# A change to a kernel

A Trainium2 kernel in raw Bass. Each change is traced through the code before it is run; then its result is given, and at the end why.

## The inputs

From the reference program:

~~~python
kernel_name = 'mk_decoder_preln_d1_seqx_r8_5bf762'
~~~

The reference program's inputs, by name, type and shape:

~~~text
x: float32 [32, 128, 128]
ctx_1024: float32 [32, 128, 128]
fside_Bx16xSxS2_0: float32 [32, 16, 128, 128]
fside_SxS2_0: float32 [128, 128]
mask_BxS2_bf0: bool [32, 128]
L0_attn_Wq: float32 [128, 128]
L0_attn_Wk: float32 [128, 128]
L0_attn_Wv: float32 [128, 128]
L0_attn_Wf: float32 [128, 256]
L0_attn_g_norm_w: float32 [32]
L0_attn_Wo: float32 [128, 128]
L0_xattn_Wq: float32 [128, 128]
L0_xattn_bq: float32 [128]
L0_xattn_Wk: float32 [128, 128]
L0_xattn_bk: float32 [128]
L0_xattn_Wv: float32 [128, 128]
L0_xattn_bv: float32 [128]
L0_xattn_Wo: float32 [128, 128]
L0_xattn_bo: float32 [128]
L0_ffn_wi: float32 [512, 128]
L0_ffn_bi: float32 [512]
L0_ffn_wo: float32 [128, 512]
L0_ffn_bo: float32 [128]
L0_ffn_lora_A: float32 [8, 16, 128]
L0_ffn_lora_B: float32 [8, 512, 16]
L0_ffn_gate_w: float32 [8, 128]
L0_ffn_gate_b: float32 [8]
~~~

## The kernel

This version passes the check below. Parts that the changes do not touch are left out, as marked.

~~~python
import concourse.bass as bass
from concourse import mybir
from contextlib import ExitStack
B, T, D = 32, 128, 128
GH, GK, GM = 4, 32, 64
XH, XD = 16, 8
XG = 4
NI = XH // XG
F, E, R = 512, 8, 16
FC = F // 128
PAIRS = B // 2
GROUP = 4
GROUPS = B // GROUP
# ... lines 14 to 27 left out
def decoder(nc, x, ctx_in, fside, amask, kmask, g_wq, g_wk, g_wv, g_wf, g_norm, g_wo,
            x_wq, x_bq, x_wk, x_bk, x_wv, x_bv, x_wo, x_bo,
            wi, bi, wo, bo, lora_a, lora_b, gate_w, gate_b, out):
    fp32, fp32r, u8 = mybir.dt.float32, mybir.dt.float32r, mybir.dt.uint8
    ALU, ACT, AX = mybir.AluOpType, mybir.ActivationFunctionType, mybir.AxisListType
    stack = ExitStack()
    with stack:
        def sb(name, shape, dt=fp32):
            return stack.enter_context(nc.sbuf_tensor(name, shape, dt))
        def sem(name):
            return stack.enter_context(nc.semaphore(name))
        X = sb("X", [128, B, D])
        ident = sb("ident", [128, 128])
        ones = sb("ones", [128, 128])
# ... lines 42 to 49 left out
        g_wo_raw = sb("g_wo_raw", [128, 128])
        g_wo_sb = sb("g_wo_sb", [128, 128])
        g_norm_col = sb("g_norm_col", [128, 1])
# ... lines 53 to 60 left out
        x_wT = sb("x_wT", [128, 4, 128])
        bq_raw = sb("bq_raw", [128, 1])
        bq_col = sb("bq_col", [128, 1])
        bk_col = sb("bk_col", [128, 1])
        bv_col = sb("bv_col", [128, 1])
        bv_wide = sb("bv_wide", [128, 128])
        bo_row = sb("bo_row", [1, 128])
        x_bias = sb("x_bias", [128, 128])
        in_head = sb("in_head", [128, XH])
        k_mask = sb("k_mask", [128, XG])
        half_mask = sb("half_mask", [128, 128])
        amask_sb = sb("amask_sb", [128, 128])
        kmask_sb = sb("kmask_sb", [128, B * 128], u8)
        la_raw = sb("la_raw", [128, 128])
        gw_raw = sb("gw_raw", [E, 128])
        woT = sb("woT", [128, FC, 128])
        laT = sb("laT", [128, 128])
        gwT = sb("gwT", [128, E])
        bi_col = sb("bi_col", [128, FC])
        neg_bi = sb("neg_bi", [128, FC])
        fbo_row = sb("fbo_row", [1, 128])
        twos = sb("twos", [1, 128])
        f_bias = sb("f_bias", [128, 128])
        gb_sb = sb("gb_sb", [128, E])
# ... lines 85 to 91 stand in the diff
        xs = sb("xs", [128, 2, 2, NT], fp32r)
        um = sb("um", [128, 2, 2, 2, NT], fp32r)
        wi_s = sb("wi_s", [128, 2, F], fp32r)
        lb_s = sb("lb_s", [128, 2, F], fp32r)
        SHARED = 20736
        shared = sb("shared", [128, SHARED])
        at = [0]
        def carve(shape):
# ... lines 100 to 102 left out
            part = shared[:, at[0]:at[0] + n]
            at[0] += n
            assert at[0] <= SHARED
            names = "abcde"[:len(shape) - 1]
            if len(names) == 1:
# ... lines 108 to 117 stand in the diff
        s_const = sem("constants_made")
        s_passed = sem("waits_passed")
        s_cstep = sem("constant_step")
        s_wT = sem("weights_transposed")
        s_wcopy = sem("transposed_weights_copied")
# ... lines 123 to 160 stand in the diff
            ins.then_inc(s_cstep, 1)
            pool.wait_ge(s_cstep, pool_steps[0])
        def fill(pool, *tiles):
            for tile, value in tiles:
                pool_step(pool, nc.gpsimd.memset(tile[:], value))
# ... lines 166 to 171 left out
        def setup_identity(pool):
            fill(pool, (minus_half, -0.5), (minus_one, -1.0), (slot_eps, GK * EPS), (eps_tile, EPS), (ident, 0.0))
            keep(pool, ident, ALU.not_equal, 0, [[-1, 128]], 1, other=1.0)
            pool.sem_inc(s_ident, 1)
        def setup_slot_masks(pool):
            fill(pool, (tri_centred, 1.0 / GATE_DIV), (head_mask, 1.0), (mask_a, -float(GK) ** -0.5), (mask_b, -1.0))
            for m in (tri_centred, mask_a, mask_b):
                keep(pool, m, ALU.is_ge, 0, [[1, 128]], -1)
            pool_step(pool, nc.gpsimd.tensor_scalar(tri_centred[0:T // 2, :], tri_centred[0:T // 2, :], -1.0 / GATE_DIV, None,
                                                    ALU.add))
            for g in range(2):
                rows = head_mask[64 * g:64 * g + 64, :]
# ... lines 184 to 189 stand in the diff
            in_block(pool, in_head, XH, XD)
            pool.sem_inc(s_const, 1)
        def turn_weights(pieces):
            for place, weight, unit in pieces:
                last = nc.tensor.transpose(place, weight, unit)
            last.then_inc(s_wT, 1)
        def setup_tensor_0(pe):
            pe.wait_ge(s_xw, XW)
            turn_weights((bank(6)[:, 128 * i:128 * i + 128], x_w_raw[:, i, :], ident[:]) for i in range(4))
# ... lines 199 to 253 stand in the diff
        qbd = carve([128, 2, 2, 2, 128])
        Ep = carve([128, 2, 2, 256])
        sp_ = carve([128, 2, 2, 256])
        spT = carve([128, 2, 2, 2, 128])
        vS = carve([128, 2, 2, 128])
        Am = carve([128, 2 * GH, 128])
        lg = carve([128, 2 * GH, GM])
        mx = carve([128, 2 * GH])
        rs = carve([128, 2, 2 * GH])
        pp = carve([128, 2, 256])
        ppT = carve([128, 2, 2, 2, 128])
        Bm = carve([128, 2 * GH, 128])
        un = carve([128, 2, 256])
        sq = carve([128, 256])
        ss = carve([128, 2 * GH])
        rt = carve([128, 2 * GH])
        rr = carve([128, 2 * GH])
        ss2 = carve([128, 2 * GH])
        on = carve([128, 2 * GH, GK])
# ... lines 273 to 278 left out
        G = {n: sem("g_" + n) for n in (
# ... lines 280 to 283 left out
        def bc(ap, n):
            return ap[:, None, :].broadcast_to([128, n, ap.shape[1]])
        def inner(ap, n):
            return ap[:, :, None].broadcast_to([128, ap.shape[1], n])
        def gsa_tensor(pe, t, par, gate, turn, intra, mix, finish, ahead, weigh=None):
            def x_turned():
# ... lines 290 to 292 left out
                for b in range(2):
                    last = nc.tensor.transpose(bank(2)[:, 128 * b:128 * b + 128], xn[:, b, :], ident[:])
# ... lines 295 to 317 left out
            def s_turned():
# ... lines 319 to 322 left out
                for b in range(2):
                    for c in range(2):
                        i = 2 * b + c
                        last = nc.tensor.transpose(bank(2)[:, 128 * i:128 * i + 128], sp_[:, q, b, 128 * c:128 * c + 128], ident[:])
# ... lines 327 to 337 left out
            def slot_logits():
                p, q = t - 2, par
                need(pe, G["am"], p + 1)
                for b in range(2):
                    for h in range(GH):
# ... lines 343 to 345 left out
            def weights_turned():
# ... lines 347 to 349 left out
                for b in range(2):
                    for c in range(2):
                        i = 2 * b + c
                        last = nc.tensor.transpose(bank(7)[:, 128 * i:128 * i + 128], pp[:, b, 128 * c:128 * c + 128], ident[:])
# ... lines 354 to 366 left out
            def outputs():
# ... lines 368 to 370 left out
                for b in range(2):
                    for h in range(GH):
                        last = nc.tensor.matmul(bank(6)[:, 128 * b + GK * h:128 * b + GK * h + GK], Bm[:, 4 * (h % 2) + 2 * b + h // 2, :],
# ... lines 374 to 419 left out
        def gsa_scalar(act, t, par, gate, turn, intra, mix, finish, ahead, weigh=None):
            def x_turned():
                need(act, G["xTp"], t + 1)
                need(act, G["vp"], t - 1)
                nc.scalar.copy(xT[:, par, :, :], bank(2)[:, 0:256].rearrange("p (b t) -> p b t", b=2)).then_inc(G["xT"], 1)
# ... lines 425 to 452 left out
            def values():
# ... lines 454 to 456 left out
                nc.scalar.copy(vS[:, q, :, :], bank(3)[:, 0:256].rearrange("p (b v) -> p b v", b=2)).then_inc(G["v"], 1)
            def s_turned():
# ... lines 459 to 461 left out
                nc.scalar.copy(spT[:, q, :, :, :].rearrange("p b c t -> p (b c t)"), bank(2)).then_inc(G["sT"], 1)
# ... lines 463 to 465 left out
            def weights_turned():
# ... lines 467 to 469 left out
                nc.scalar.copy(ppT[:, q, :, :, :].rearrange("p b c t -> p (b c t)"), bank(7)).then_inc(G["ppT"], 1)
            def outputs():
# ... lines 472 to 474 left out
                nc.scalar.copy(un[:, q, :], bank(6)[:, 0:256]).then_inc(G["un"], 1)
            def outputs_turned():
# ... lines 477 to 479 left out
                nc.scalar.copy(onT[:].rearrange("p b t -> p (b t)"), bank(2)[:, 0:256]).then_inc(G["onT"], 1)
# ... lines 481 to 508 left out
        def gsa_stats(dve, p):
            need(dve, G["aggr"], 2 * p)
            for b in range(2):
                nc.vector.bn_stats(stats[:, b, :], X[:, 2 * p + b, :]).then_inc(G["stats"], 1)
# ... lines 513 to 516 left out
        def gsa_vector(dve, t, par, gate, turn, intra, mix, finish, ahead, sums=None, squares=None):
            def log_sigmoid():
# ... lines 519 to 522 left out
                nc.vector.scalar_tensor_tensor(LS[:].rearrange("p b n -> p (b n)"),
                                               banks[:, 0:2, :].rearrange("p b n -> p (b n)"), 0.0,
                                               wk[:].rearrange("p b n -> p (b n)"), ALU.min, ALU.subtract).then_inc(G["ls"], 1)
            def silu():
# ... lines 527 to 529 left out
                nc.vector.tensor_tensor(qkT[:, q, :, :, :].rearrange("p w b t -> p (w b t)"), bank(0), sg[:],
                                        ALU.mult).then_inc(G["silu"], 1)
            def slots():
# ... lines 533 to 536 left out
                nc.vector.scalar_tensor_tensor(sp_[:, q, :, :].rearrange("p b m -> p (b m)"),
                                               dec[:].rearrange("p b m -> p (b m)"), 1.0, bank(3),
                                               ALU.subtract, ALU.mult).then_inc(G["s"], 1)
            def causal_attention():
# ... lines 541 to 543 left out
                nc.vector.tensor_tensor(Am[:], banks[:, 4:6, :].rearrange("p a (h t) -> p (a h) t", t=128),
                                        bc(mask_a[:], 2 * GH), ALU.mult).then_inc(G["am"], 1)
            def slot_logits():
# ... lines 547 to 549 left out
                nc.vector.tensor_tensor(lgp, lgp, Ep[:, q, :, :].rearrange("p b (h m) -> p (b h) m", m=GM), ALU.mult).then_inc(G["lgts"], 1)
            def slot_maxima():
# ... lines 552 to 554 left out
                nc.vector.tensor_reduce(mx[:], lgp, AX.X, ALU.max).then_inc(G["mx"], 1)
                need(dve, G["mx"], p + 1)
                need(dve, G["pp"], p)
                nc.vector.tensor_tensor(lg[:], lgp, inner(mx[:], GM), ALU.subtract).then_inc(G["shift"], 1)
            def slot_sums():
                p, q = t - 2, par
                need(dve, G["p"], p + 1)
                nc.vector.tensor_reduce(rs[:, q, :], lg[:], AX.X, ALU.add).then_inc(G["sum"], 1)
            def causal_mix():
# ... lines 564 to 566 left out
                nc.vector.tensor_tensor(Bm[:], banks[:, 6:8, :].rearrange("p a (h t) -> p (a h) t", t=128),
                                        bc(mask_b[:], 2 * GH), ALU.mult).then_inc(G["bm"], 1)
            def mean_squares():
# ... lines 570 to 572 left out
                nc.vector.tensor_reduce(ss[:], sq[:].rearrange("p (h v) -> p h v", v=GK), AX.X, ALU.add).then_inc(G["ss"], 1)
            def add_to_stream():
# ... lines 575 to 577 left out
                nc.vector.tensor_tensor(x1, bank(3)[:, 0:256].rearrange("p (b d) -> p b d", b=2), x1, ALU.add).then_inc(G["x1"], 1)
# ... lines 579 to 601 left out
        def gsa_rstd(pool, p):
# ... lines 603 to 605 left out
            nc.gpsimd.tensor_tensor(lower[:, 0:2], meanvar[:, 0:2, 0], minus_one[:, 0:2], ALU.mult).then_inc(G["lower"], 1)
            nc.gpsimd.tensor_tensor(vareps[:, 0:2], meanvar[:, 0:2, 1], eps_tile[:, 0:2], ALU.add).then_inc(G["vareps"], 1)
# ... lines 608 to 612 left out
            nc.gpsimd.tensor_tensor(neg_mean[:, 0:2], lower[:, 0:2], rstd[:, 0:2], ALU.mult).then_inc(G["neg"], 1)
        def gsa_pool(pool, t, par, gate, turn, intra, mix, finish, ahead, norms=None):
            def heads_apart():
# ... lines 616 to 620 left out
                nc.gpsimd.tensor_tensor(qbd[:, q, :, :, :], queries, heads, ALU.mult).then_inc(G["qbd"], 1)
            def squares():
# ... lines 623 to 625 left out
                nc.gpsimd.tensor_tensor(sq[:], un[:, q, :], un[:, q, :], ALU.mult).then_inc(G["sq"], 1)
            def floors():
# ... lines 628 to 630 left out
                nc.gpsimd.tensor_tensor(rt[:], rs[:, q, :], rs[:, q, :], ALU.mult).then_inc(G["rt"], 1)
                need(pool, G["rt"], p + 1)
                nc.gpsimd.tensor_tensor(rt[:], rt[:], slot_eps[:, 0:2 * GH], ALU.mult).then_inc(G["rt1"], 1)
            def root():
# ... lines 635 to 638 left out
                nc.gpsimd.tensor_tensor(ss2[:], rt[:], ss[:], ALU.add).then_inc(G["rt2"], 1)
                need(pool, G["rt2"], p + 1)
                need(pool, G["on"], p)
                nc.gpsimd.tensor_tensor(rr[:], ss2[:], minus_half[:, 0:2 * GH], ALU.pow).then_inc(G["r"], 1)
            def outputs_normalised():
# ... lines 644 to 646 left out
                nc.gpsimd.tensor_tensor(on[:], un[:, q, :].rearrange("p (h v) -> p h v", v=GK), inner(rr[:], GK),
                                        ALU.mult).then_inc(G["on"], 1)
            def slot_weights():
# ... lines 650 to 652 left out
                nc.gpsimd.tensor_tensor(pp[:].rearrange("p b m -> p (b m)"), lg[:].rearrange("p h m -> p (h m)"),
                                        Ep[:, q, :, :].rearrange("p b m -> p (b m)"), ALU.mult).then_inc(G["pp"], 1)
# ... lines 655 to 668 left out
        def gsa_peeled(tick, t):
            tick(t, t % 2, *(0 <= t - k < PAIRS for k in (0, 1, 2, 3, 4, -1)))
# ... lines 671 to 694 left out
        C = {n: sem("c_" + n) for n in (
            "stats", "aggr", "vareps", "rstd", "xn", "xbias", "Tp", "T", "qkp", "q", "k", "kbd", "cm", "fm",
            "sc", "tt", "ex", "rc", "rx", "Rp", "RT", "pt", "ptD", "ptA", "pv", "oT", "yv", "v", "x2")}
        s_ctx = [sem(f"c_ctx_loaded{i}") for i in range(2)]
        s_fs = [sem(f"c_fside_loaded{i}") for i in range(2)]
# ... lines 700 to 705 left out
        def x_masks(dve, k):
            need(dve, C["fm"], k)
            km = kmask_sb[:, bass.ds(k * T, T)]
            nc.vector.scalar_tensor_tensor(cm[:], km, -3.0e38, half_mask[:], ALU.mult, ALU.add).then_inc(C["cm"], 1)
        def x_biases(pool, k, m, q):
# ... lines 711 to 713 left out
            nc.gpsimd.tensor_tensor(fm[:, q, :, :], fs[:, q, :, :], bc(cm[:], XH), ALU.add).then_inc(C["fm"], 1)
        def x_tensor(pe, m, q, norm, project, scores, attend, finish):
# ... lines 716 to 727 left out
            def inputs_turned():
# ... lines 729 to 735 left out
                nc.tensor.transpose(bank(0)[:, 128:256], ctxb[:, q, :], ident[:]).then_inc(C["Tp"], 1)
            def reciprocals_turned():
                need(pe, C["rx"], n)
                need(pe, C["oT"], n - 1)
                nc.tensor.transpose(bank(7)[:, 0:128], rx[:].rearrange("p h d -> p (h d)"), ident[:]).then_inc(C["Rp"], 1)
            def queries_keys():
                need(pe, C["T"], n + 3)
                nc.tensor.matmul(bank(0)[:, 0:128], x_wT[:, 0, :], xT2[:], start=True, stop=True)
                nc.tensor.matmul(bank(0)[:, 128:256], x_wT[:, 1, :], cT[:, q, :], start=True, stop=True).then_inc(C["qkp"], 1)
# ... lines 745 to 795 left out
        def x_scalar(act, m, q, norm, project, scores, attend, finish):
# ... lines 797 to 804 left out
            def inputs_turned():
# ... lines 806 to 808 left out
                nc.scalar.copy(cT[:, q, :], bank(0)[:, 128:256]).then_inc(C["T"], 1)
            def queries_keys():
                need(act, C["qkp"], n + 3)
                need(act, C["sc"], 4 * n + 4)
                nc.scalar.activation(qx[:, q, :], bank(0)[:, 0:128], ACT.Identity, bias=bq_col[:],
                                     scale=0.5 * float(XD) ** -0.5).then_inc(C["q"], 1)
                need(act, C["kbd"], n + 2)
                nc.scalar.activation(kx[:], bank(0)[:, 128:256], ACT.Identity, bias=bk_col[:]).then_inc(C["k"], 1)
            def reciprocals_turned():
                need(act, C["Rp"], n)
                need(act, C["oT"], n - 1)
                nc.scalar.copy(RT[:], bank(7)[:, 0:128]).then_inc(C["RT"], 1)
            def weights_turned():
                need(act, C["pt"], 4 * n + 4)
                need(act, C["pv"], n - 1)
                nc.scalar.copy(PTs[:, q, 3, :], bank(3)).then_inc(C["ptA"], 1)
# ... lines 825 to 843 left out
        def x_vector(dve, m, q, norm, project, scores, attend, finish):
# ... lines 845 to 864 left out
            def normalise():
                need(dve, C["rstd"], n + 4)
                need(dve, C["Tp"], n + 3)
                nc.vector.tensor_scalar(xn2[:], x_row(m, q, 3), meanvar[:, 0, 0:1], rstd[:, 0:1],
                                        ALU.subtract, ALU.mult).then_inc(C["xn"], 1)
            def outputs():
                need(dve, C["pv"], n)
                need(dve, C["yv"], n + 1)
                nc.vector.tensor_tensor(oTs[:], bank(7)[:, 0:128], RT[:], ALU.mult).then_inc(C["oT"], 1)
# ... lines 874 to 880 left out
            def reciprocals_spread():
                need(dve, C["rc"], n + 1)
                need(dve, C["Rp"], n)
                nc.vector.tensor_copy(rx[:], inner(rc[:], XD)).then_inc(C["rx"], 1)
            def add_to_stream():
                need(dve, C["yv"], n + 2)
                need(dve, C["xbias"], n)
                nc.vector.tensor_tensor(x_row(m, q, -1), bank(0)[:, 0:128], x_row(m, q, -1), ALU.add).then_inc(C["x2"], 1)
            def values():
                need(dve, C["yv"], n + 2)
                need(dve, C["pv"], n)
                dst = vp[:, o, :].rearrange("p (i j w) -> p i j w", i=NI, j=XG)[:, :, :, 0:XD]
                nc.vector.tensor_copy(dst, bank(0)[:, 128:256].rearrange("p (i j d) -> p i j d", i=NI, j=XG)).then_inc(C["v"], 1)
# ... lines 894 to 923 left out
        def x_pool(pool, m, q, norm, project, scores, attend, finish):
            n = 2 * m + q
            def output_bias():
                need(pool, C["xn"], n + 3)
                nc.gpsimd.tensor_tensor(x_row(m, q, 2), x_row(m, q, 2), x_bias[:], ALU.add).then_inc(C["xbias"], 1)
            def roots():
                need(pool, C["aggr"], n + 4)
                need(pool, C["rstd"], n + 3)
                nc.gpsimd.tensor_tensor(vareps[:, 0:1], meanvar[:, 0, 1:2], eps_tile[:, 0:1], ALU.add).then_inc(C["vareps"], 1)
# ... lines 933 to 935 left out
            def keys_apart():
                need(pool, C["k"], n + 3)
                need(pool, C["sc"], 4 * n + 4)
                nc.gpsimd.tensor_tensor(kbd[:, q, :, :], bc(kx[:], XG), inner(k_mask[:], 128), ALU.mult).then_inc(C["kbd"], 1)
# ... lines 940 to 958 left out
        def x_loads(sp):
            def load(m, q):
                n = 2 * m + q
                need(sp, C["Tp"], n - 1)
                sp.dma_start(ctxb[:, q, :], ctx_in[bass.ds(n, 1)].rearrange("o s d -> (o s) d")).then_inc(s_ctx[q], 16)
                need(sp, C["fm"], n - 1)
                bias = fside[bass.ds(n, 1)].rearrange("o h t s -> (o t) h s")
                for half in range(2):
                    rows = slice(64 * half, 64 * half + 64)
                    sp.dma_start(fs[rows, q, :, :], bias[rows, :, :]).then_inc(s_fs[q], 16)
# ... lines 969 to 995 left out
        M = {n: sem("f_" + n) for n in (
# ... lines 997 to 1000 left out
        s_out = [sem(f"stored{i}") for i in range(2)]
        def f_tensor(pe, m, q, norm, route, expert):
# ... lines 1003 to 1016 left out
            def lora_inner():
                need(pe, M["xT"], t + 1)
                nc.tensor.matmul(bank(1), laT[:], xT3[:, q, :], start=True, stop=True).then_inc(M["up"], 1)
# ... lines 1020 to 1032 left out
            def first(c):
# ... lines 1034 to 1037 left out
                product(bank(2 + c % 2), lb_s[:, :, 128 * c:128 * c + 128], um[:, o, 0, :, :], False, True).then_inc(M["i1"], 1)
# ... lines 1039 to 1071 left out
        def f_scalar(act, m, q, norm, route, expert):
            t = 2 * m + q
            p = t - 1
            def relu(c):
                need(act, M["i1"], FC * p + c + 1)
                need(act, M["h"], FC * (p - 1) + c + 1)
                nc.scalar.activation(r1[:, c, :], bank(2 + c % 2), ACT.Relu, bias=bi_col[:, c:c + 1]).then_inc(M["r1"], 1)
            def x_turned():
                need(act, M["Tp"], t + 1)
                need(act, M["x_low"], t - 1)
                nc.scalar.copy(xT3[:, q, :], bank(1)).then_inc(M["xT"], 1)
            def x_high():
                need(act, M["xT"], t + 1)
                need(act, M["i1"], FC * (t - 1))
                nc.scalar.copy(xs[:, q, HIGH, :], xT3[:, q, :]).then_inc(M["x_high"], 1)
            def lora_inner():
                need(act, M["up"], t + 1)
                need(act, M["u_low"], t)
                nc.scalar.copy(uT[:], bank(1)).then_inc(M["uT"], 1)
                need(act, M["uT"], t + 1)
                need(act, M["um"], t)
                nc.scalar.copy(us[:, HIGH, :], uT[:]).then_inc(M["u_high"], 1)
# ... lines 1094 to 1111 left out
        def f_vector(dve, m, q, norm, route, expert):
# ... lines 1113 to 1120 left out
            def statistics():
                need(dve, M["aggr"], GROUP * (t + 1))
                src = x3(1)
                for b in range(GROUP):
                    nc.vector.bn_stats(stats[:, b, :], src[:, b, :]).then_inc(M["stats"], 1)
# ... lines 1126 to 1129 left out
            def normalise():
                need(dve, M["rstd"], t + 2)
                need(dve, M["Tp"], t + 1)
                src = x3(1)
# ... lines 1134 to 1143 left out
            def ranks():
# ... lines 1145 to 1155 left out
                step(nc.vector.tensor_reduce(rank[:], beats[:].rearrange("p b e j -> p (b e) j"), AX.X, ALU.add), "rank")
            def choices():
                need(dve, M["rank"], t + 1)
                need(dve, M["hp"], t)
                wide = inner(rank[:], R)
                h0 = hot[:, 0, :, :].rearrange("p b (e r) -> p (b e) r", r=R)
                h1 = hot[:, 1, :, :].rearrange("p b (e r) -> p (b e) r", r=R)
                step(nc.vector.tensor_scalar(h0, wide, 0.0, None, ALU.is_equal), "hot1")
                nc.vector.scalar_tensor_tensor(h1, wide, 1.0, h0, ALU.is_equal, ALU.subtract).then_inc(M["hot"], 1)
            def gates():
                step(nc.vector.tensor_scalar(top[:], rank[:], 2.0, None, ALU.is_lt), "top")
                step(nc.vector.tensor_tensor(top[:], top[:], ex[:].rearrange("p b e -> p (b e)"), ALU.mult), "et")
                nc.vector.tensor_reduce(num[:], top[:].rearrange("p (b e) -> p b e", e=E), AX.X, ALU.add).then_inc(M["num"], 1)
                step(nc.vector.tensor_reduce(den[:], ex[:], AX.X, ALU.add), "den")
# ... lines 1170 to 1173 left out
                nc.vector.tensor_tensor(vs[:, q, :], num[:], rden[:], ALU.mult).then_inc(M["vs"], 1)
            def chosen_inner():
                need(dve, M["hp"], t + 1)
                need(dve, M["u_low"], t + 1)
                need(dve, M["i2"], FC * (t - 1))
                for w in range(2):
                    for part in (HIGH, LOW):
                        last = nc.vector.tensor_tensor(um[:, q, w, part, :], bank(5 + w), us[:, part, :], ALU.mult)
                last.then_inc(M["um"], 1)
            def hidden(c):
                need(dve, M["i2"], FC * p + c + 1)
                need(dve, M["y"], p)
                nc.vector.scalar_tensor_tensor(hT[:, c, :], bank(2 + c % 2), neg_bi[:, c:c + 1], r1[:, c, :],
                                               ALU.max, ALU.add).then_inc(M["h"], 1)
            def add_to_stream():
# ... lines 1189 to 1192 left out
                for b in range(GROUP):
                    last = nc.vector.scalar_tensor_tensor(y3[:, o, b, :], bank(7)[:, 128 * b:128 * b + 128], vs[:, o, b:b + 1],
                                                          old[:, b, :], ALU.mult, ALU.add)
# ... lines 1196 to 1218 left out
        def f_pool(pool, m, q, norm, route, expert):
            t = 2 * m + q
            def roots():
                need(pool, M["aggr"], GROUP * (t + 2))
                need(pool, M["rstd"], t + 1)
                nc.gpsimd.tensor_tensor(vareps[:], meanvar[:, :, 1], eps_tile[:, 0:GROUP], ALU.add).then_inc(M["vareps"], 1)
# ... lines 1225 to 1227 left out
            def x_low():
                need(pool, M["x_high"], t + 1)
                nc.gpsimd.tensor_tensor(xs[:, q, LOW, :], xT3[:, q, :], xs[:, q, HIGH, :], ALU.subtract).then_inc(M["x_low"], 1)
            def u_low():
                need(pool, M["u_high"], t + 1)
                nc.gpsimd.tensor_tensor(us[:, LOW, :], uT[:], us[:, HIGH, :], ALU.subtract).then_inc(M["u_low"], 1)
            def output_bias():
                need(pool, M["vs"], t + 1)
                need(pool, M["added"], t)
                nc.gpsimd.tensor_tensor(gated_bias[:], bc(f_bias[:], GROUP), inner(vs[:, q, :], 128), ALU.mult).then_inc(M["bias"], 1)
                need(pool, M["bias"], t + 1)
                x3 = X[:, bass.ds(GROUP * t, GROUP), :]
                nc.gpsimd.tensor_tensor(x3, x3, gated_bias[:], ALU.add).then_inc(M["added"], 1)
# ... lines 1241 to 1253 left out
        def f_stores(sp):
            for q in range(2):
                sp.sem_inc(s_out[q], 16)
            with sp.Fori(0, GROUPS // 2, 1) as m:
                for q in range(2):
                    g = 2 * m + q
                    sp.wait_ge(M["out"], g + 1)
                    sp.dma_start(out_d[:, bass.ds(GROUP * g, GROUP), :], y3[:, q, :, :]).then_inc(s_out[q], 16)
            for q in range(2):
                sp.wait_ge(s_out[q], 16 * (GROUPS // 2 + 1))
        blk = stack.enter_context(nc.Block())
        @blk.sync
        def _(sp):
            setup_sync(sp)
            x_loads(sp)
            f_stores(sp)
        @blk.gpsimd
        def _(pool):
            gsa = lambda *a: gsa_pool(pool, *a)
            cross = lambda *a: x_pool(pool, *a)
            experts = lambda *a: f_pool(pool, *a)
            setup_identity(pool)
# ... lines 1276 to 1281 stand in the diff
            x_biases(pool, 0, 0, 0)
            gsa_loop(pool, gsa)
            gsa_peeled(gsa, PAIRS - 2)
            x_biases(pool, 1, 0, 1)
            gsa_peeled(gsa, PAIRS - 1)
            pool.wait_ge(G["xn"], PAIRS)
            x_peeled(cross, -3)
# ... lines 1289 to 1295 stand in the diff
            gsa(PAIRS + 1, 1, False, False, True, True, False, False, False)
            x_peeled(cross, -1)
            gsa(PAIRS + 1, 1, False, False, False, False, False, False, True)
            gsa(PAIRS + 2, 0, False, False, False, True, False, False, False)
# ... lines 1300 to 1303 left out
            for n in range(B - 4, B - 2):
                x_peeled(cross, n)
            pool.wait_ge(C["xn"], B)
            f_peeled(experts, -1)
            for n in range(B - 2, B):
                x_peeled(cross, n)
            f_peeled(experts, 0)
            x_peeled(cross, B)
            f_peeled(experts, 1)
            f_loop(pool, experts)
            for t in range(GROUPS - 2, GROUPS + 1):
                f_peeled(experts, t)
        @blk.scalar
        def _(act):
# ... lines 1318 to 1338 stand in the diff
            x_peeled(cross, -2)
            gsa(PAIRS + 1, 1, False, False, True, True, True, False, False)
            x_peeled(cross, -1)
            gsa(PAIRS + 1, 1, False, False, False, False, False, False, True)
            gsa(PAIRS + 2, 0, False, False, False, True, False, False)
            x_peeled(cross, 0)
            gsa(PAIRS + 2, 0, False, False, False, False, True, False)
            x_peeled(cross, 1)
            gsa_peeled(gsa, PAIRS + 3)
# ... lines 1348 to 1354 stand in the diff
                x_peeled(cross, n)
            f_peeled(experts, 0)
            x_peeled(cross, B)
            f_peeled(experts, 1)
# ... lines 1359 to 1361 left out
        @blk.vector
        def _(dve):
            gsa = lambda *a: gsa_vector(dve, *a)
            cross = lambda *a: x_vector(dve, *a)
# ... lines 1366 to 1380 stand in the diff
            x_masks(dve, 0)
            gsa_loop(dve, gsa)
            x_masks(dve, 1)
            for t in range(PAIRS - 2, PAIRS):
                gsa_peeled(gsa, t)
# ... lines 1386 to 1388 left out
            gsa_peeled(gsa, PAIRS)
# ... lines 1390 to 1397 left out
            gsa_peeled(gsa, PAIRS + 3)
            dve.wait_ge(G["x1"], PAIRS)
            x_loop(dve, cross)
            for n in range(B - 4, B - 2):
                x_peeled(cross, n)
            dve.wait_ge(C["xn"], B)
            dve.wait_ge(C["x2"], 2 * GROUP)
            f_peeled(experts, -1)
            for n in range(B - 2, B):
                x_peeled(cross, n)
            f_peeled(experts, 0)
            x_peeled(cross, B)
            dve.wait_ge(C["x2"], B)
# ... lines 1411 to 1413 left out
                f_peeled(experts, t)
        @blk.tensor
        def _(pe):
            gsa = lambda *a: gsa_tensor(pe, *a)
            cross = lambda *a: x_tensor(pe, *a)
            experts = lambda *a: f_tensor(pe, *a)
            pe.wait_ge(s_ident, 1)
# ... lines 1421 to 1433 stand in the diff
            gsa_loop(pe, gsa)
            for t in range(PAIRS - 2, PAIRS + 1):
                gsa_peeled(gsa, t)
            pe.wait_ge(G["silu"], PAIRS)
# ... lines 1438 to 1455 left out
            gsa_peeled(gsa, PAIRS + 3)
            pe.wait_ge(G["x1"], PAIRS)
            x_loop(pe, cross)
            for n in range(B - 4, B - 2):
                x_peeled(cross, n)
            f_peeled(experts, -1)
            for n in range(B - 2, B):
                x_peeled(cross, n)
            pe.wait_ge(C["tt"], 4 * B)
            f_peeled(experts, 0)
            x_peeled(cross, B)
            pe.wait_ge(C["x2"], B)
# ... lines 1468 to 1475 left out
def kernel(**inputs):
# ... lines 1477 to 1486 left out
    out = nc.dram_tensor("out_dram", (B, T, D), _mybir.dt.float32, kind="ExternalOutput").ap()
# ... lines 1488 to 1490 left out
~~~

## The check

Each version is built for the chip and then run in the instruction-level simulator with its race detector on. The run must end, and the outputs must be finite and agree with the reference within bounds. A version can fail by a data race, a semaphore race, a deadlock, NaN or inf, wrong values, a read of memory that it has not written, or a refusal by the build. The simulator fills memory that was never written with NaN and refuses most reads of bytes that still belong to an earlier tile.

## Change 1, to the kernel above

~~~diff
--- before.py
+++ after.py
@@ -85,7 +85,7 @@
         before = sb("before", [128, E, E])
         P = sb("c_P", [128, 2, XH, 128])
         spare = P[:].rearrange("p q (n c) t -> p (q n) c t", c=FC)
-        x_w_raw, wi_raw, lb_raw, wo_raw, bi_wide = (spare[:, k, :, :] for k in range(5))
+        x_w_raw, wi_raw, lb_raw, wo_raw, bi_wide, lb_in = (spare[:, k, :, :] for k in range(6))
         HIGH, LOW = 0, 1
         PASSES = ((HIGH, HIGH), (HIGH, LOW), (LOW, HIGH))
         NT = GROUP * 128
@@ -108,10 +108,13 @@
                 return part
             return part.rearrange(f"p ({' '.join(names)}) -> p {' '.join(names)}", **dict(zip(names, shape[1:])))
         banks = stack.enter_context(nc.psum_tensor("banks", [128, 8, 512], fp32))
-        s_x = [sem(f"x_loaded{i}") for i in range(4)]
+        s_x = [sem(f"x_loaded{i}") for i in range(6)]
         s_gw = sem("slot_weights_loaded")
+        s_go = sem("slot_output_weights_loaded")
         s_xw = sem("cross_weights_loaded")
         s_fw = sem("expert_weights_loaded")
+        s_lb = sem("lora_b_ordered")
+        s_small = sem("small_weights_loaded")
         s_km = sem("key_mask_loaded")
         s_ident = sem("identity_made")
         s_masks = sem("slot_masks_made")
@@ -123,38 +126,43 @@
         s_dconst = sem("vector_constants_made")
         x_d = x.rearrange("b t d -> t b d")
         out_d = out.rearrange("b t d -> t b d")
-        XC = B // 4
+        X_PARTS = ((0, 2), (2, 4), (4, 8), (8, 16), (16, 24), (24, 32))
         def bank(i):
             return banks[:, i, :]
+        def x_part(sp, i):
+            lo, hi = X_PARTS[i]
+            sp.dma_start(X[:, lo:hi, :], x_d[:, lo:hi, :]).then_inc(s_x[i], 16)
         def setup_sync(sp):
-            sp.dma_start(X[:, 0:XC, :], x_d[:, 0:XC, :]).then_inc(s_x[0], 16)
+            x_part(sp, 0)
             for src, lo in ((g_wq, 0), (g_wk, 128), (g_wf, 256)):
                 sp.dma_start(g_wqkf[:, lo:lo + src.shape[1]], src).then_inc(s_gw, 16)
             sp.dma_start(g_wv_sb[:], g_wv).then_inc(s_gw, 16)
-            sp.dma_start(g_wo_raw[:], g_wo).then_inc(s_gw, 16)
-            for h in range(GH):
-                sp.dma_start(g_norm_col[GK * h:GK * h + GK, :], g_norm[:, None]).then_inc(s_gw, 16)
-            for i, w in enumerate((x_wq, x_wk, x_wv, x_wo)):
-                sp.dma_start(x_w_raw[:, i, :], w).then_inc(s_xw, 16)
-            for dst, src in ((bq_raw, x_bq), (bk_col, x_bk), (bv_col, x_bv)):
-                sp.dma_start(dst[:], src[:, None]).then_inc(s_xw, 16)
-            sp.dma_start(bo_row[:], x_bo[None, :]).then_inc(s_xw, 16)
-            sp.dma_start(amask_sb[:], amask).then_inc(s_xw, 16)
+            x_part(sp, 1)
             sp.dma_start(wi_raw, wi.rearrange("(c p) d -> p c d", p=128)).then_inc(s_fw, 16)
+            sp.dma_start(lb_in.rearrange("p c k -> p (c k)").rearrange("p (e n) -> p e n", e=E),
+                         lora_b.rearrange("e (p c) r -> p e (c r)", c=FC)).then_inc(s_fw, 16)
             sp.dma_start(wo_raw, wo.rearrange("d (c f) -> d c f", c=FC)).then_inc(s_fw, 16)
-            for c in range(FC):
-                sp.dma_start(lb_raw[:, c, :].rearrange("p (e r) -> p e r", r=R),
-                             lora_b[:, c * 128:(c + 1) * 128, :].rearrange("e p r -> p e r")).then_inc(s_fw, 16)
             sp.dma_start(la_raw[:], lora_a.rearrange("e r d -> (e r) d")).then_inc(s_fw, 16)
             sp.dma_start(gw_raw[:], gate_w).then_inc(s_fw, 16)
             for c in range(FC):
-                sp.dma_start(bi_col[:, c:c + 1], bi[c * 128:(c + 1) * 128, None]).then_inc(s_fw, 16)
-            sp.dma_start(fbo_row[:], bo[None, :]).then_inc(s_fw, 16)
-            sp.dma_start(gb_sb[:], gate_b[None, :].broadcast_to([128, E])).then_inc(s_fw, 16)
-            for c in range(1, 4):
-                sp.dma_start(X[:, c * XC:(c + 1) * XC, :], x_d[:, c * XC:(c + 1) * XC, :]).then_inc(s_x[c], 16)
+                sp.dma_start(bi_col[:, c:c + 1], bi[c * 128:(c + 1) * 128, None]).then_inc(s_small, 16)
+            sp.dma_start(fbo_row[:], bo[None, :]).then_inc(s_small, 16)
+            sp.dma_start(gb_sb[:], gate_b[None, :].broadcast_to([128, E])).then_inc(s_small, 16)
+            x_part(sp, 2)
+            sp.dma_start(g_wo_raw[:], g_wo).then_inc(s_go, 16)
+            for h in range(GH):
+                sp.dma_start(g_norm_col[GK * h:GK * h + GK, :], g_norm[:, None]).then_inc(s_go, 16)
+            for i in range(3, 6):
+                x_part(sp, i)
             sp.dma_start(kmask_sb[:], kmask.rearrange("b s -> (b s)")[None, :].broadcast_to([128, B * 128])).then_inc(s_km, 16)
-        GW, XW, FW = 16 * 9, 16 * 9, 16 * (2 + FC + 2 + FC + 2)
+        def setup_loads(act):
+            for i, w in enumerate((x_wq, x_wk, x_wv, x_wo)):
+                act.dma_start(x_w_raw[:, i, :], w).then_inc(s_xw, 16)
+            for dst, src in ((bq_raw, x_bq), (bk_col, x_bk), (bv_col, x_bv)):
+                act.dma_start(dst[:], src[:, None]).then_inc(s_xw, 16)
+            act.dma_start(bo_row[:], x_bo[None, :]).then_inc(s_xw, 16)
+            act.dma_start(amask_sb[:], amask).then_inc(s_xw, 16)
+        GW, GO, XW, FW, SMALL = 16 * 4, 16 * 5, 16 * 9, 16 * 5, 16 * (FC + 2)
         pool_steps = [0]
         def pool_step(pool, ins):
             pool_steps[0] += 1
@@ -184,6 +192,10 @@
                 keep(pool, rows, ALU.is_ge, 0, [[-GK, 2]], 1)
                 keep(pool, rows, ALU.is_ge, GK - 1, [[GK, 2]], -1)
             pool.sem_inc(s_masks, 1)
+        def setup_lora(pool):
+            pool.wait_ge(s_fw, FW)
+            nc.gpsimd.tensor_copy(lb_raw.rearrange("p c (e r) -> p c e r", r=R),
+                                  lb_in.rearrange("p c k -> p (c k)").rearrange("p (e c r) -> p c e r", e=E, c=FC)).then_inc(s_lb, 1)
         def setup_constants(pool):
             fill(pool, (ones, 1.0), (twos, 2.0), (vp, 0.0), (in_head, 1.0), (before, 1.0))
             keep(pool, before, ALU.is_gt, 0, [[1, E], [-1, E]], 0)
@@ -199,55 +211,54 @@
         def setup_tensor_1(pe):
             pe.wait_ge(s_fw, FW)
             turn_weights((bank(7)[:, 128 * c:128 * c + 128], wi_raw[:, c, :], ident[:]) for c in range(FC))
-            pe.wait_ge(s_wcopy, 1)
-            turn_weights((bank(6)[:, 128 * c:128 * c + 128], wo_raw[:, c, :], ident[:]) for c in range(FC))
-            turn_weights((bank(4)[:, 128 * c:128 * c + 128], lb_raw[:, c, :], ident[:]) for c in range(FC))
-            turn_weights(((bank(5)[:, 0:128], la_raw[:], ident[:]), (bank(5)[:, 128:128 + E], gw_raw[:], ident[0:E, 0:E])))
+            turn_weights(((bank(3)[:, 0:128], la_raw[:], ident[:]), (bank(3)[:, 128:128 + E], gw_raw[:], ident[0:E, 0:E])))
+            turn_weights((bank(5)[:, 128 * c:128 * c + 128], wo_raw[:, c, :], ident[:]) for c in range(FC))
+            pe.wait_ge(s_lb, 1)
+            places = bank(4).rearrange("k (p c) -> k c p", c=FC)
+            turn_weights((places[:, c, :], lb_raw[:, c, :], ident[:]) for c in range(FC))
         def setup_tensor_2(pe):
             pe.wait_ge(s_const, 1)
-            pe.wait_ge(s_wcopy, 3)
-            pe.wait_ge(s_dconst, 3)
+            pe.wait_ge(s_wcopy, 4)
+            pe.wait_ge(s_dconst, 2)
+            pe.wait_ge(s_small, SMALL)
             nc.tensor.matmul(bank(6)[:, 0:128], bv_wide[:], x_wT[:, 3, :], start=True, stop=False)
             nc.tensor.matmul(bank(6)[:, 0:128], ones[0:1, :], bo_row[:], start=False, stop=True)
             for c in range(FC):
                 nc.tensor.matmul(bank(6)[:, 128:256], bi_wide[:, c, :], woT[:, c, :], start=(c == 0), stop=False)
             nc.tensor.matmul(bank(6)[:, 128:256], twos[:], fbo_row[:], start=False, stop=True).then_inc(s_wT, 1)
-        def setup_scalar_0(act):
-            act.wait_ge(s_wT, 1)
-            nc.scalar.copy(x_wT[:].rearrange("p i d -> p (i d)"), bank(6)).then_inc(s_wcopy, 1)
-        def setup_scalar_1(act):
-            act.wait_ge(s_wT, 2)
-            nc.scalar.copy(wi_s[:, HIGH, :], bank(7)).then_inc(s_wcopy, 1)
-            act.wait_ge(s_wT, 3)
-            nc.scalar.copy(woT[:].rearrange("p i d -> p (i d)"), bank(6)).then_inc(s_wcopy, 1)
-            act.wait_ge(s_wT, 4)
-            nc.scalar.copy(lb_s[:, HIGH, :], bank(4)).then_inc(s_wcopy, 1)
-            act.wait_ge(s_wT, 5)
-            nc.scalar.copy(laT[:], bank(5)[:, 0:128])
-            nc.scalar.copy(gwT[:], bank(5)[:, 128:128 + E]).then_inc(s_wcopy, 1)
-        def setup_scalar_2(act):
-            act.wait_ge(s_wT, 6)
-            nc.scalar.copy(x_bias[:], bank(6)[:, 0:128])
-            nc.scalar.copy(f_bias[:], bank(6)[:, 128:256]).then_inc(s_wcopy, 1)
-        def setup_vector(dve):
+        def setup_vector_0(dve):
+            dve.wait_ge(s_xw, XW)
+            nc.vector.tensor_scalar(half_mask[:], amask_sb[:], 0.5, None, ALU.mult)
+            nc.vector.tensor_scalar(bq_col[:], bq_raw[:], 0.5 * float(XD) ** -0.5, None, ALU.mult)
+            nc.vector.tensor_copy(bv_wide[:], bv_col[:].broadcast_to([128, 128])).then_inc(s_dconst, 1)
+            dve.wait_ge(s_small, SMALL)
+            nc.vector.tensor_scalar(neg_bi[:], bi_col[:], -1.0, None, ALU.mult)
+            nc.vector.tensor_copy(bi_wide, bi_col[:, :, None].broadcast_to([128, FC, 128])).then_inc(s_dconst, 1)
+            dve.wait_ge(s_wT, 1)
+            nc.vector.tensor_copy(x_wT[:].rearrange("p i d -> p (i d)"), bank(6)).then_inc(s_wcopy, 1)
+            dve.wait_ge(s_wT, 2)
+            nc.vector.tensor_copy(wi_s[:, HIGH, :], bank(7)).then_inc(s_wcopy, 1)
+            dve.wait_ge(s_wT, 3)
+            nc.vector.tensor_copy(laT[:], bank(3)[:, 0:128])
+            nc.vector.tensor_copy(gwT[:], bank(3)[:, 128:128 + E]).then_inc(s_wcopy, 1)
+        def setup_vector_1(dve):
+            dve.wait_ge(s_wT, 4)
+            nc.vector.tensor_copy(woT[:].rearrange("p i d -> p (i d)"), bank(5)).then_inc(s_wcopy, 1)
+            dve.wait_ge(s_wT, 5)
+            nc.vector.tensor_copy(lb_s[:, HIGH, :], bank(4)).then_inc(s_wcopy, 1)
+            dve.wait_ge(s_wcopy, 2)
+            nc.vector.tensor_tensor(wi_s[:, LOW, :], bank(7), wi_s[:, HIGH, :], ALU.subtract).then_inc(s_dconst, 1)
+            dve.wait_ge(s_wcopy, 5)
+            nc.vector.tensor_tensor(lb_s[:, LOW, :], bank(4), lb_s[:, HIGH, :], ALU.subtract).then_inc(s_dconst, 1)
             dve.wait_ge(s_const, 1)
-            dve.wait_ge(s_gw, GW)
+            dve.wait_ge(s_go, GO)
+            nc.vector.tensor_reduce(k_mask[:], in_head[:].rearrange("p (i j) -> p j i", j=XG), AX.X, ALU.add)
             nc.vector.tensor_scalar(g_wo_sb[:], g_wo_raw[:], g_norm_col[:], float(GK) ** 0.5, ALU.mult,
                                     ALU.mult).then_inc(s_dconst, 1)
-            dve.wait_ge(s_xw, XW)
-            nc.vector.tensor_reduce(k_mask[:], in_head[:].rearrange("p (i j) -> p j i", j=XG), AX.X, ALU.add)
-            nc.vector.tensor_scalar(half_mask[:], amask_sb[:], 0.5, None, ALU.mult)
-            nc.vector.tensor_scalar(bq_col[:], bq_raw[:], 0.5 * float(XD) ** -0.5, None, ALU.mult)
-            nc.vector.tensor_scalar(bv_wide[:], ones[:], bv_col[:], None, ALU.mult).then_inc(s_dconst, 1)
-            dve.wait_ge(s_fw, FW)
-            nc.vector.tensor_scalar(neg_bi[:], bi_col[:], -1.0, None, ALU.mult)
-            for c in range(FC):
-                last = nc.vector.tensor_scalar(bi_wide[:, c, :], ones[:], bi_col[:, c:c + 1], None, ALU.mult)
-            last.then_inc(s_dconst, 1)
-            dve.wait_ge(s_wcopy, 2)
-            nc.vector.tensor_tensor(wi_s[:, LOW, :], bank(7), wi_s[:, HIGH, :], ALU.subtract).then_inc(s_dconst, 1)
-            dve.wait_ge(s_wcopy, 4)
-            nc.vector.tensor_tensor(lb_s[:, LOW, :], bank(4), lb_s[:, HIGH, :], ALU.subtract).then_inc(s_dconst, 1)
+        def setup_vector_2(dve):
+            dve.wait_ge(s_wT, 6)
+            nc.vector.tensor_copy(x_bias[:], bank(6)[:, 0:128])
+            nc.vector.tensor_copy(f_bias[:], bank(6)[:, 128:256]).then_inc(s_wcopy, 1)
         xn = carve([128, 2, 128])
         xT = carve([128, 2, 2, 128])
         qkT = carve([128, 2, 2, 2, 128])
@@ -1276,6 +1287,7 @@
             gsa_rstd(pool, 0)
             setup_slot_masks(pool)
             gsa_peeled(gsa, 0)
+            setup_lora(pool)
             setup_constants(pool)
             for t in range(1, 6):
                 gsa_peeled(gsa, t)
@@ -1289,7 +1301,7 @@
             gsa_peeled(gsa, PAIRS)
             pool.wait_ge(s_xw, XW)
             pool.wait_ge(s_wcopy, 6)
-            pool.wait_ge(s_dconst, 2)
+            pool.wait_ge(s_dconst, 5)
             pool.wait_ge(G["s"], PAIRS)
             pool.wait_ge(G["silu"], PAIRS)
             x_peeled(cross, -2)
@@ -1318,21 +1330,18 @@
             gsa = lambda *a: gsa_scalar(act, *a)
             cross = lambda *a: x_scalar(act, *a)
             experts = lambda *a: f_scalar(act, *a)
+            setup_loads(act)
             nc.scalar.preload_act_table_set("natural_log_exp_and_others")
             gsa_normalise(act, 0)
-            gsa_peeled(gsa, 0)
-            setup_scalar_0(act)
-            gsa_peeled(gsa, 1)
-            setup_scalar_1(act)
+            for t in range(0, 2):
+                gsa_peeled(gsa, t)
             act.wait_ge(s_const, 1)
-            gsa_peeled(gsa, 2)
-            setup_scalar_2(act)
-            for t in range(3, 6):
+            for t in range(2, 6):
                 gsa_peeled(gsa, t)
             gsa_loop(act, gsa)
             for t in range(PAIRS - 2, PAIRS + 1):
                 gsa_peeled(gsa, t)
-            act.wait_ge(s_dconst, 2)
+            act.wait_ge(s_dconst, 5)
             act.wait_ge(s_xw, XW)
             act.wait_ge(G["s"], PAIRS)
             act.wait_ge(G["silu"], PAIRS)
@@ -1348,7 +1357,7 @@
             x_loop(act, cross)
             for n in range(B - 4, B - 2):
                 x_peeled(cross, n)
-            act.wait_ge(s_fw, FW)
+            act.wait_ge(s_small, SMALL)
             act.wait_ge(G["x1"], PAIRS)
             f_peeled(experts, -1)
             for n in range(B - 2, B):
@@ -1366,15 +1375,21 @@
             experts = lambda *a: f_vector(dve, *a)
             dve.wait_ge(s_x[0], 16)
             gsa_stats(dve, 0)
-            gsa_peeled(gsa, 0)
+            dve.wait_ge(s_x[1], 16)
+            gsa(0, 0, False, False, False, False, False, True)
+            setup_vector_0(dve)
+            gsa(0, 0, True, False, False, False, False, False)
             dve.wait_ge(s_masks, 1)
-            gsa_peeled(gsa, 1)
-            setup_vector(dve)
+            dve.wait_ge(s_x[2], 16)
+            gsa(1, 1, False, True, False, False, False, True)
+            setup_vector_1(dve)
+            gsa(1, 1, True, False, False, False, False, False)
+            setup_vector_2(dve)
             gsa_peeled(gsa, 2)
-            dve.wait_ge(s_x[1], 16)
+            dve.wait_ge(s_x[3], 16)
             gsa_peeled(gsa, 3)
-            dve.wait_ge(s_x[2], 16)
-            dve.wait_ge(s_x[3], 16)
+            dve.wait_ge(s_x[4], 16)
+            dve.wait_ge(s_x[5], 16)
             for t in range(4, 6):
                 gsa_peeled(gsa, t)
             dve.wait_ge(s_km, 16)
@@ -1421,13 +1436,14 @@
             pe.wait_ge(s_gw, GW)
             gsa_peeled(gsa, 0)
             setup_tensor_0(pe)
+            setup_tensor_1(pe)
             pe.wait_ge(s_masks, 1)
+            pe.wait_ge(s_wcopy, 3)
             gsa_peeled(gsa, 1)
-            setup_tensor_1(pe)
+            setup_tensor_2(pe)
             pe.wait_ge(s_wcopy, 5)
             pe.wait_ge(s_dconst, 5)
             gsa_peeled(gsa, 2)
-            setup_tensor_2(pe)
             pe.wait_ge(s_wcopy, 6)
             for t in range(3, 6):
                 gsa_peeled(gsa, t)
~~~

### Trace

1. Inventory, in diff order.
   - `spare` gains `lb_in`, index 5 of `range(6)`.
   - Semaphores: `s_x` grows to 6; `s_go`, `s_lb` and `s_small` are new.
   - `X_PARTS` and `x_part` replace `XC`. SP loads are reordered. `setup_loads` moves nine cross-weight DMAs to the scalar queue. The totals become GW, GO, XW, FW and SMALL.
   - `setup_lora` on Pool permutes `lb_in` into `lb_raw`.
   - `setup_tensor_1`: la/gw go to bank 3, wo to bank 5, and lb to bank 4 with strided places. `setup_tensor_2` has new waits.
   - All scalar setup copies move to the vector engine as `setup_vector_0/1/2`; `s_wcopy` and `s_dconst` are renumbered.
   - Call sites change: Pool calls `setup_lora` and waits `s_dconst` 5; ACT loses its copies; DVE splits ticks 0 and 1; PE runs tensor_1 before tick 1 and tensor_2 before tick 2.

2. Does index 5 exist? `P` is [128, 2, 16, 128] and `c=FC`=4, so n=4 and `(q n)`=8. Indices 0 to 5 are distinct 512-column pieces.

3. Semaphore totals.
   - `s_gw`: wq, wk, wf, wv = 4, matching `16 * 4`.
   - `s_go`: g_wo plus four norm rows = 5.
   - `s_xw`: 4+3+1+1 = 9.
   - `s_fw`: wi, lb_in, wo, la, gw = 5.
   - `s_small`: 4 bi columns, fbo, gb = 6 = FC+2.
   - Each `s_x[i]` gets 16 once.
   
   Every wait asks for the full total. The Trainium skill's DMA page says only the full increment shows that data has landed, so no partial count is relied on.

4. Is each X part waited for before its first read? `gsa_stats(dve, p)` reads `X[:, 2*p + b, :]`, and the flag `ahead` is true for t+1.
   - Pair 0 reads 0..1 after `s_x[0]`.
   - The ahead call at t=0 reads 2..3 after `s_x[1]`.
   - t=1 reads 4..5 after `s_x[2]`; t=2 reads 6..7, still in part 2 (4 to 8).
   - t=3 reads 8..9 after `s_x[3]`.
   - Parts 4 and 5 are waited for before t=4.
   
   The scalar normalisation of a pair uses statistics derived from those reads, so it follows them.

5. Lora layout. `lora_b` is (8, 512, 16). `"e (p c) r -> p e (c r)"` gives f = 4p+c, and (c r) is 64 contiguous elements. Pool reads `(e c r)` as `p c e r` and writes `lb_raw[p, c, (e r)]`. Transposed, partition is k=(e r) and column is p. `bank(4).rearrange("k (p c) -> k c p", c=FC)` puts it at column 4p+c = f. For p=127, c=3 that is column 511. `lb_s[:, HIGH, :]` therefore receives f in natural order. The transposes are 4-byte, so the paired-slot rule for narrow transposes does not touch the stride. Pool uses SBUF only, and `s_fw` precedes its read.

6. PE and DVE counting. `s_wT`: x_w 1, wi 2, la/gw 3, wo 4, lb 5, biases 6. `s_wcopy` is now incremented only by DVE: x_wT 1, wi 2, laT/gwT 3, woT 4, lb 5, biases 6. `s_dconst`: bv_wide 1, bi_wide 2, wi LOW 3, lb LOW 4, g_wo_sb 5 (k_mask issued before it). Each is incremented only by compute instructions of one engine, so no wait can be met by a different increment.

7. Do consumers of moved data still wait?
   - `setup_tensor_2` reads x_wT and woT (`s_wcopy` 4), bv_wide and bi_wide (`s_dconst` 2), ones/twos (`s_const`), fbo_row (`s_small`), and bo_row (`s_xw`, waited in `setup_tensor_0`).
   - `g_wo_sb` is covered by PE's `s_dconst` 5 before tick 2.
   - Pool's k_mask and ACT's bq_col are covered by 5.
   - ACT's bi_col is covered by `s_small`.
   - Pool's x_bias and f_bias are covered by `s_wcopy` 6.
   
   On DVE, the LOW subtractions read HIGH just written; `dve.wait_ge(s_wcopy, 2)` and `dve.wait_ge(s_wcopy, 5)` order them. bv_wide and bi_wide no longer read `ones`, so `s_const` is not needed there.

8. PSUM reuse.
   - Bank 6: x_w read is wcopy 1; tensor_2 rewrites after wcopy 4. Its DVE reads end at wcopy 6, awaited before tick 3. Tick 2 runs in between; the former PE order put tensor_2's bank-6 writes after tick 2 with no wait on tick readers, and the wait on 6 stands before tick 3 in both. The PE lines of tick 2 are left out.
   - Banks 4, 5, 7: last reads at dconst 4, wcopy 4 and dconst 3; PE waits 5 and 5 before tick 2. Tick 1 now runs while they are live. Formerly PE wrote banks 7 and 4 right after tick 1 with no wait on tick readers, consistent with tick 1 leaving them alone.
   - Bank 3: written after tick 0, released by `pe.wait_ge(s_wcopy, 3)` before tick 1. Does tick 0 use it? Its visible readers in the ticks are `values`, `slots` and `add_to_stream`. `values` writes `vS[:, q]` with its own q, unlike `x_turned`'s `par`, which fits a later stage. The exact lines are left out; nothing printed shows a conflict.

9. Can the new order cycle? DVE `setup_vector_0` needs `s_wT` 3. PE reaches that after tick 0, which has only gate work, and before `pe.wait_ge(s_lb, 1)`. Pool reaches `setup_lora` after its tick 0. Any need there for DVE's gate(0) is met, because DVE passes `s_wT` 3 without `s_lb`. Then `s_wT` 5 follows, and PE enters tick 1. DVE `setup_vector_1` needs `s_wT` 5 (before tick 1), `s_const` (Pool, after `setup_lora`) and `s_go`. PE tensor_2 needs wcopy 4, which DVE supplies before gate(1). `setup_vector_2` needs `s_wT` 6 after gate(1), so PE tick 1 can finish.

10. Does DVE turn(1), called ahead of gate(1), need gate(1)? Turn handles pair 0. `pe.wait_ge(G["silu"], PAIRS)` follows tick PAIRS, which suggests silu belongs to turn and must free bank 0 before pair 1 projects. The scalar order is left out, so this stays a residual risk rather than a finding. The eight arguments match `t, par, gate, turn, intra, mix, finish, ahead`, and the two calls together cover the original flags.

11. `P` overlay: scores later overwrite `lb_in`. Pool's read reaches PE through `s_lb`, then DVE through `s_wT` 5, and ACT waits `s_dconst` 5. This ordering holds. DMA issue from ACT is an allowed HWDGE queue, and the change adds five semaphores, though the total cannot be formed.

12. Weighing: no fault follows from the printed lines. The riskiest new access is la/gw in bank 3 between ticks 0 and 1, closed on the far side by `pe.wait_ge(s_wcopy, 3)`; next is the DVE tick 1 split. The forecast is that the version passes.

Verdict before the run: it passes the check (chance of passing: 84 in 100).

### Result

The version passed the check. It also gave the right result on a Trainium2 chip.

## Why change 1 passed

A near version failed with a semaphore race:

~~~text
SemaphoreRace: SP (I-70) increments semaphore 106:slot_weights_loaded from 64 to 80 and is not ordered after PE (I-3601)'s wait for it >= 64, which can be met by SP (I-53) (incremented it to 16), SP (I-54) (incremented it to 32), SP (I-55) (incremented it to 48), SP (I-56) (incremented it to 64) and also by SP (I-54) (incremented it to 32), SP (I-55) (incremented it to 48), SP (I-56) (incremented it to 64) and this update: on hardware the wait may pass after either.
~~~

From that version to this one:

~~~diff
--- before.py
+++ after.py
@@ -111,4 +111,5 @@
         s_x = [sem(f"x_loaded{i}") for i in range(6)]
         s_gw = sem("slot_weights_loaded")
+        s_go = sem("slot_output_weights_loaded")
         s_xw = sem("cross_weights_loaded")
         s_fw = sem("expert_weights_loaded")
@@ -149,7 +150,7 @@
             sp.dma_start(gb_sb[:], gate_b[None, :].broadcast_to([128, E])).then_inc(s_small, 16)
             x_part(sp, 2)
-            sp.dma_start(g_wo_raw[:], g_wo).then_inc(s_gw, 16)
+            sp.dma_start(g_wo_raw[:], g_wo).then_inc(s_go, 16)
             for h in range(GH):
-                sp.dma_start(g_norm_col[GK * h:GK * h + GK, :], g_norm[:, None]).then_inc(s_gw, 16)
+                sp.dma_start(g_norm_col[GK * h:GK * h + GK, :], g_norm[:, None]).then_inc(s_go, 16)
             for i in range(3, 6):
                 x_part(sp, i)
@@ -162,5 +163,5 @@
             act.dma_start(bo_row[:], x_bo[None, :]).then_inc(s_xw, 16)
             act.dma_start(amask_sb[:], amask).then_inc(s_xw, 16)
-        GW_FIRST, GW, XW, FW, SMALL = 16 * 4, 16 * 9, 16 * 9, 16 * 5, 16 * (FC + 2)
+        GW, GO, XW, FW, SMALL = 16 * 4, 16 * 5, 16 * 9, 16 * 5, 16 * (FC + 2)
         pool_steps = [0]
         def pool_step(pool, ins):
@@ -251,5 +252,5 @@
             nc.vector.tensor_tensor(lb_s[:, LOW, :], bank(4), lb_s[:, HIGH, :], ALU.subtract).then_inc(s_dconst, 1)
             dve.wait_ge(s_const, 1)
-            dve.wait_ge(s_gw, GW)
+            dve.wait_ge(s_go, GO)
             nc.vector.tensor_reduce(k_mask[:], in_head[:].rearrange("p (i j) -> p j i", j=XG), AX.X, ALU.add)
             nc.vector.tensor_scalar(g_wo_sb[:], g_wo_raw[:], g_norm_col[:], float(GK) ** 0.5, ALU.mult,
@@ -1433,5 +1434,5 @@
             experts = lambda *a: f_tensor(pe, *a)
             pe.wait_ge(s_ident, 1)
-            pe.wait_ge(s_gw, GW_FIRST)
+            pe.wait_ge(s_gw, GW)
             gsa_peeled(gsa, 0)
             setup_tensor_0(pe)
~~~

The change brings PE's start forward: `pe.wait_ge(s_gw, GW)` with GW = 64 now covers only the loads of `g_wq`, `g_wk`, `g_wf` and `g_wv`. The `g_wo` load and the four `g_norm` loads come later on SP and count on `s_go`, which `setup_vector_1` awaits at GO = 80. Four DMAs of 16 make exactly 64 on `s_gw`, so the wait passes only when all four have landed.

The near version let those five later loads raise `s_gw` too, up to 144, while PE waited for `GW_FIRST` = 64. Its message says I-70, likely the `g_wo_raw` load, raises the count from 64 to 80 unordered with PE's wait, so I-54, I-55, I-56 and I-70 could meet it without I-53. I-53 is likely the `g_wq` load; PE could then have read its columns stale.

The rule is stated by the message, and by the Trainium skill's DMA page: DMAs in flight that share a semaphore can fill a count together, and DMAs of one issuing engine do not complete in order. The kernel before the change had all nine loads on `s_gw`, but its printed waits on that semaphore, PE's and the vector engine's, took the full 144. The near version was not run on a chip; this one gave the right result there.

The trace in hindsight. Step 3 decided it: four DMAs on `s_gw`, five on `s_go`, and "Every wait asks for the full total", which a recount confirms for `s_gw`, `s_go`, `s_xw`, `s_fw`, `s_small` and each `s_x`.

Step 9 says "tick 0, which has only gate work" of PE: at t = 0 the k = -1 flag, `ahead`, is true as well, as step 4 had said; whether PE itself does any work under that flag is not printed.

Steps 8 and 10 rested on left-out lines: which banks ticks 0 to 2 use, and the scalar order against the split DVE tick 1. Step 11's overlay claim also partly did, since the writers of `P` are not printed. The pass settles the doubts on bank 3 and on the tick 1 split for the simulator, and the chip run gave right values.

To carry over. When a change makes one engine wait for only the first few DMAs of a semaphore, check that no later DMA increments that semaphore without being ordered after the wait or after the increments that the wait counts; otherwise a count below the full total does not identify which transfers landed.
